# A change to a kernel

A Trainium2 kernel in raw Bass. Each change is traced through the code before it is run; then its result is given, and at the end why.

## The inputs

From the reference program:

~~~python
kernel_name = 'mk_xattn_ffn_d2_seqx_r8_1c0767'
~~~

The reference program's inputs, by name, type and shape:

~~~text
x: float32 [4, 256, 256]
ctx_512: float32 [4, 256, 64]
mask_SxS2_bk1: bool [256, 256]
mask_BxS2_bf0: bool [4, 256]
L0_xattn_W_k: float32 [64, 64]
L0_xattn_b_k: float32 [64]
L0_xattn_ln_gamma: float32 [256]
L0_xattn_ln_beta: float32 [256]
L0_ffn_gate_w: float32 [256, 8]
L0_ffn_w1: float32 [8, 256, 1024]
L0_ffn_b1: float32 [8, 1024]
L0_ffn_w2: float32 [8, 1024, 256]
L0_ffn_b2: float32 [8, 256]
L0_ffn_wd: float32 [8, 256, 32]
L0_ffn_wu: float32 [8, 32, 256]
L0_ffn_sw1: float32 [256, 1024]
L0_ffn_sb1: float32 [1024]
L0_ffn_sw2: float32 [1024, 256]
L0_ffn_sb2: float32 [256]
L0_ffn_swd: float32 [256, 32]
L0_ffn_swu: float32 [32, 256]
L1_xattn_Wq: float32 [64, 64]
L1_xattn_bq: float32 [64]
L1_xattn_Wk: float32 [64, 64]
L1_xattn_bk: float32 [64]
L1_ffn_lut: float32 [16]
L1_ffn_gate_idx: int32 [688, 256]
L1_ffn_up_idx: int32 [688, 256]
L1_ffn_down_idx: int32 [256, 688]
~~~

## The kernel

This version passes the check below. Parts that the changes do not touch are left out, as marked.

~~~python
from contextlib import ExitStack
import concourse.bass as bass
from concourse import mybir
F32 = mybir.dt.float32
F32R = mybir.dt.float32r
BF16 = mybir.dt.bfloat16
I32 = mybir.dt.int32
U32 = mybir.dt.uint32
U8 = mybir.dt.uint8
ALU = mybir.AluOpType
ACT = mybir.ActivationFunctionType
AX = mybir.AxisListType
P = 128
B, S, D = 4, 256, 256
NTOK = B * S
T = NTOK // P
HT = T // 2
DK = D // P
H = 64
E, TOPK, RANK = 8, 2, 32
HID = 1024
CAP = int(NTOK * 1.25 / E)
SLOTS = TOPK * CAP
NF = HID // P
STEPS = NF + 1
UNITS = E + 2
UTOK = NTOK // 2
AHEAD = 6
LAG = 2
RING = 3
INTER, LUTN = 688, 16
NG = -(-INTER // P)
LASTG = INTER - (NG - 1) * P
FULL = INTER - LASTG
GATE0, UP0, BOTH0, DOWN0 = 0, DK * FULL, 2 * DK * FULL, 2 * DK * FULL + DK * P
GRING, GLAG = 4, 3
LUTW = DOWN0 + NG * D
JOBS = E
JW = LUTW // JOBS
JOPS = 21
SHARE = 3
BIG = 1.0e6
LOWEST = -3.4028235e38
CONSTS = 9 + E
TOKEN = D + TOPK
ROW = TOKEN + 1
def program(nc, t):
    xbuf = t["xbuf"]
    ctx = ExitStack()
    with ctx:
        def sb(name, shape, dt=F32):
            return ctx.enter_context(nc.sbuf_tensor(name, shape, dt))
        def sem(name):
            return ctx.enter_context(nc.semaphore(name))
        ident = sb("ident", [P, P])
        before = sb("before", [P, P], BF16)
# ... lines 57 to 130 left out
        hb = [ctx.enter_context(nc.psum_tensor(f"hb{i}", [P, 512], F32)) for i in range(RING)]
        yb = [ctx.enter_context(nc.psum_tensor(f"yb{i}", [P, 512], F32)) for i in range(2)]
        tb = [ctx.enter_context(nc.psum_tensor(f"tb{i}", [P, 512], F32)) for i in range(2)]
        rb = ctx.enter_context(nc.psum_tensor("rb", [P, 512], F32))
# ... lines 135 to 163 left out
        bst_ok = sem("bst_ok")
# ... lines 165 to 204 left out
        mm2 = sem("mm2")
        third_mm = sem("third_mm")
        y_read = sem("y_read")
        shared_read = sem("shared_read")
        lk = sem("lk")
        nmr_ok = sem("nmr_ok")
# ... lines 211 to 222 left out
        def third(pack, src, q):
            return pack[src, :, q * 3 * D:(q + 1) * 3 * D].rearrange("p (s n) -> p s n", n=D)
        def blocks_of(shared):
            return UTOK // P if shared else SLOTS // P
        def hidden(s, shared, turn):
            if shared:
                at = turn * NF * SLOTS + s % RING * UTOK
                return h32[:, at:at + UTOK]
            at = (turn * NF + s) * SLOTS
            return h32[:, at:at + SLOTS]
        def product(r):
            return h32[:, r * 2 * S:r * 2 * S + S]
        def gate_of(r):
            return h32[:, r * 2 * S + S:(r + 1) * 2 * S]
        def u_is(u, n):
            return isinstance(u, int) and u == n
        def exp_rows(which, b):
            if b < 2:
                return sm[:, b, :, :]
            if which == 0:
                return scores[:, 2 * b:2 * b + 2, :]
            return xg[:, b - 2, 0:2, 0:S]
        def columns_of(shared):
            return UTOK if shared else SLOTS
        @block.sync
        def _(sp):
# ... lines 249 to 272 left out
            def refill(u, src, turn):
                for q in range(3):
                    sp.wait_ge(w_lo_ok, (u - 1) * STEPS + 3 * q + 3)
                    sp.dma_start(raw1[:, 3 * q:3 * q + 3, :], third(t["w1pack"], src, q)).then_inc(raw1_in[q], 16)
                if u_is(u, 2):
                    sp.wait_ge(mm2, STEPS)
                elif not u_is(u, 1):
                    sp.wait_ge(third_mm, u - 2)
                for q in range(3):
                    sp.dma_start(raw2[:, turn, 3 * q:3 * q + 3, :], third(t["w2pack"], src, q))\
                        .then_inc(raw2_in[turn][q], 16)
            def load_rows(u, turn, reused=True):
                rows = t["xbuf"][u - 1, :, :]
                sp.wait_ge(scattered, 16 * T * TOPK)
                if u_is(u, 1):
                    sp.wait_ge(sc_mm, B)
                if reused:
                    sp.wait_ge(wsel_ok, u - 2)
                sp.dma_start(xg[:, turn, 0:2, :], rows[0:2 * P, :].rearrange("(c p) d -> p c d", p=P))\
                    .then_inc(xg_in[turn], 16)
                sp.dma_start(xg[0:H, turn, 2, :], rows[2 * P:SLOTS, :]).then_inc(xg_in[turn], 16)
                sp.dma_start(xg[H:P, turn, 2, D:ROW], rows[2 * P:SLOTS, D:ROW]).then_inc(xg_in[turn], 16)
            def keep_x(half):
                ts = slice(HT * half, HT * half + HT)
                rows = t["xacc"][UTOK * half:UTOK * half + UTOK, :]
                sp.dma_start(rows.rearrange("(i p) d -> p i d", p=P), x[:, ts, :]).then_inc(x_kept, 16)
# ... lines 299 to 303 left out
            refill(2, 2, 0)
            sp.wait_ge(shared_read, 2)
            keep_x(0)
            def load_codes(job):
                sp.wait_ge(lk, job * JOPS - JOPS + 4)
                at = slice(job * JW, job * JW + JW) if isinstance(job, int) else bass.ds(job * JW, JW)
                sp.dma_start(idx32[:, :], t["idx"][:, at]).then_inc(idx_in, 16)
# ... lines 311 to 330 left out
        def _(gp):
# ... lines 332 to 365 left out
            done = {"vare": 0}
            def inv_std(stage, b, eps):
                ts = slice(2 * b, 2 * b + 2)
                gp.wait_ge(mv_ok[stage], 2 * b + 2)
                gp.tensor_scalar(vare[:, stage, ts], mv[:, stage, ts, 1], eps, None, ALU.add).then_inc(vare_ok, 1)
                done["vare"] += 1
                gp.wait_ge(vare_ok, done["vare"])
                gp.tensor_tensor(rstd[:, stage, ts], vare[:, stage, ts], minus_half[:, :], ALU.pow)\
                    .then_inc(rstd_ok[stage], 1)
            def split_lo(j, slot):
                gp.wait_ge(w_hi_ok, j + 1)
                gp.tensor_tensor(w_lo[:, slot, :], raw1[:, slot, :], w_hi[:, slot, :].bitcast(F32), ALU.subtract)\
                    .then_inc(w_lo_ok, 1)
            def gain(b):
                gp.wait_ge(sm_in, 2 * b + 2)
                both = exp_rows(0, b)
                gp.tensor_tensor(both, both, gamma[:, :].unsqueeze(1).broadcast_to([P, 2, S]), ALU.mult)\
                    .then_inc(gain_ok, 1)
            for b in range(B):
                inv_std(0, b, 1e-5)
            gp.wait_ge(ln_in, 32)
            for b in range(B):
                inv_std(1, b, S * 1e-6)
                split_lo(b, b)
                gain(b)
            inv_std(2, 0, 1e-5)
            inv_std(2, 1, 1e-5)
            for j in range(4, STEPS - 3):
                split_lo(j, j)
            inv_std(2, 2, 1e-5)
            inv_std(2, 3, 1e-5)
            for j in range(6, STEPS):
                split_lo(j, j)
            gp.wait_ge(xbuf_zero, 16 * E + 16)
            rows = t["xbuf"].rearrange("e s d -> (e s) d")
            def scatter(tile):
                for k in range(TOPK):
                    gp.indirect_dma_start(rows, bass.IndirectOffsetOnAxis(ap=put_i[:, tile, k:k + 1], axis=0),
                                          xn[:, tile, :], None, bounds_check=E * SLOTS - 1, oob_is_err=False)\
                        .then_inc(scattered, 16)
            for half in range(2):
                gp.wait_ge(put_ok, half + 1)
                gp.wait_ge(wtok_ok, half + 1)
                for tile in range(HT * half, HT * half + HT):
                    scatter(tile)
            gp.wait_ge(w_lo_ok, STEPS + SHARE)
            for j in range(STEPS + SHARE, STEPS + AHEAD):
                split_lo(j, j % STEPS)
            acc_third = t["xacc"].rearrange("r (h d) -> (r h) d", d=P)
            def scatter_y(u, turn):
                gp.wait_ge(slot_ok, u)
                if not u_is(u, 1):
                    gp.wait_ge(y_out[0], u * 32 - 32)
                    gp.wait_ge(y_out[1], u * 16 - 16)
                gp.wait_ge(y_read, u * 3)
                gp.wait_ge(x_kept, 32)
                for c in range(2):
                    gp.indirect_dma_start(t["xacc"], bass.IndirectOffsetOnAxis(ap=slot_i[:, turn, c:c + 1], axis=0),
                                          ysb[:, c, :], None, compute_op=ALU.add).then_inc(y_out[0], 16)
                gp.indirect_dma_start(acc_third, bass.IndirectOffsetOnAxis(ap=slot_i[:, turn, 2:3], axis=0),
                                      ysb[:, 2, 0:P], None, compute_op=ALU.add).then_inc(y_out[1], 16)
            def unit(u, turn):
                for s in range(STEPS):
                    split_lo(u * STEPS + s + AHEAD, (s + AHEAD) % STEPS)
                    if s == 2 and not u_is(u, 1):
                        scatter_y(u - 1, 1 - turn)
            for u in range(1, E + 1):
                unit(u, u % 2)
            for s in range(STEPS - AHEAD):
                split_lo((E + 1) * STEPS + s + AHEAD, s + AHEAD)
            scatter_y(E, 0)
            inv_std(3, 0, 1e-5)
            inv_std(3, 1, 1e-5)
            inv_std(4, 0, 1e-5)
            for n in range(B * NG):
                gp.wait_ge(prod_ok, n + 1)
                r = n % GRING
                gp.tensor_tensor(h_lo[:, r, 0:S], product(r), h_hi[:, r, 0:S].bitcast(F32), ALU.subtract)\
                    .then_inc(g_lo_ok, 1)
                if n == 1:
                    inv_std(4, 1, 1e-5)
                elif n == 3:
                    inv_std(3, 2, 1e-5)
                elif n == 4:
                    inv_std(3, 3, 1e-5)
                elif n == 8:
                    inv_std(4, 2, 1e-5)
                elif n == 13:
                    inv_std(4, 3, 1e-5)
        @block.tensor
        def _(pe):
            pe.wait_ge(ctx_in, 32)
            for n in range(2):
                pe.matmul(hb[n][0:H, :], projw[:, 0, :], ctxT[:, n * 512:(n + 1) * 512], start=True, stop=True)\
                    .then_inc(proj_mm, 1)
            pe.wait_ge(consts_ok, CONSTS)
            def transpose_p(b):
                pe.wait_ge(p_ok, 2 * b + 2)
                if b >= 2:
                    pe.wait_ge(pT_sb, b - 1)
                for i in range(2):
                    for k in range(2):
                        mm = pe.transpose(tb[b % 2][:, k * S + i * P:k * S + (i + 1) * P],
                                          xn[:, 2 * b + i, k * P:(k + 1) * P], ident[:, :])
                mm.then_inc(pT_mm, 1)
            def mix(b):
                pe.wait_ge(pT_sb, b + 1)
                pe.wait_ge(proj_sb, 3 + b)
                if b >= 2:
                    pe.wait_ge(outT_sb, b - 1)
                for k in range(2):
                    mm = pe.matmul(yb[b % 2][0:H, 0:S], kv[:, 2 * b + k, :], pT[:, b % 2, k, :],
                                   start=(k == 0), stop=(k == 1))
                mm.then_inc(outT_mm, 1)
            def similar(b):
                pe.wait_ge(outT_sb, b + 1)
                if b == RING:
                    pe.wait_ge(sm_in, 2)
                for i in range(2):
                    mm = pe.matmul(hb[b % RING][:, i * S:(i + 1) * S], outT[:, b % 2, i * P:(i + 1) * P],
                                   kvT[:, b * S:(b + 1) * S], start=True, stop=True)
                mm.then_inc(sim_mm, 1)
            def values(b):
                for j in (2 * b, 2 * b + 1):
                    mm = pe.matmul(hb[2][:, j * H:(j + 1) * H] if b == 0 else rb[:, j * H:(j + 1) * H],
                                   ctxT[:, j * P:(j + 1) * P], projw[:, 0, :], start=True, stop=True)
                mm.then_inc(proj_mm, 1)
            transpose_p(0)
            values(0)
            transpose_p(1)
            mix(0)
            values(1)
            similar(0)
            mix(1)
            transpose_p(2)
            values(2)
            similar(1)
            mix(2)
            transpose_p(3)
            values(3)
# ... lines 506 to 514 left out
            def score(b):
                pe.wait_ge(qk_sb, 4)
                if b == 3:
                    pe.wait_ge(sc_sb, 3)
                for i in range(2):
                    mm = pe.matmul(sc_banks[b][:, i * S:(i + 1) * S], qT[:, b // 2, b % 2, i * P:(i + 1) * P],
                                   kT[:, b * S:(b + 1) * S], start=True, stop=True)
                mm.then_inc(sc_mm, 1)
            score(0)
            score(1)
            def transpose_rows(rows, blocks, width):
                for k in range(DK):
                    for c in range(blocks):
                        n = min(P, width - c * P)
                        mm = pe.transpose(tb[k][:, c * P:c * P + n], rows(c)[0:n, k * P:(k + 1) * P],
                                          ident[0:n, 0:n])
                mm.then_inc(xT_mm, 1)
            def token_rows(half):
                pe.wait_ge(xn_ok, HT * half + HT)
                if half:
                    pe.wait_ge(xT_lo_ok, 1)
                transpose_rows(lambda c: xn[:, HT * half + c, :], HT, UTOK)
            def logits_of(half):
                pe.wait_ge(xT_lo_ok, half + 1)
                for n in range(2 * DK):
                    k, a = n % DK, (xT_hi, xT_lo)[n // DK]
                    mm = pe.matmul(lt_banks[half][:, :], gate_parts[:, k, :], a[:, half, k, :],
                                   start=(n == 0), stop=(n == 3))
                mm.then_inc(logitsT_mm, 1)
            def logits_rows(half):
                pe.wait_ge(logitsT_sb, half + 1)
                for j in range(HT):
                    at = (HT * half + j) * P
                    mm = pe.transpose(ct_banks[half][:, j * 2 * E:(j + 1) * 2 * E], logitsT[:, at:at + P],
                                      ident[0:2 * E, 0:2 * E])
                mm.then_inc(logits_mm, 1)
# ... lines 551 to 566 left out
            def first(g, u, s, shared, turn):
                pe.wait_ge(w_lo_ok, g + 1)
                if not isinstance(g, int) or g >= RING:
                    pe.wait_ge(h32_ok, g - RING + 1)
                n = columns_of(shared)
                terms = [(w, a, k) for k in range(DK) for w, a in ((w_hi, xT_hi), (w_lo, xT_hi), (w_hi, xT_lo))]
                for i, (w, a, k) in enumerate(terms):
                    mm = pe.matmul(hb[s % RING][:, 0:n], w[:, s, k * P:(k + 1) * P], a[:, turn, k, 0:n],
                                   start=(i == 0), stop=(i == len(terms) - 1))
                mm.then_inc(mm1, 1)
            def second(g, s, shared, turn, loads=None):
                if loads is not None and s % 3 == 0:
                    pe.wait_ge(raw2_in[turn][s // 3], loads)
                pe.wait_ge(h32_ok, g + 1)
                for c in range(blocks_of(shared)):
                    rows = slice(c * P, (c + 1) * P)
                    mm = pe.matmul(yb[c // 2][:, (c % 2) * D:(c % 2 + 1) * D],
                                   hidden(s, shared, turn)[:, rows] if s < NF else lowrank[:, rows],
                                   raw2[:, turn, s, :],
                                   start=(s == 0 and c % 2 == 0), stop=(s == STEPS - 1), skip_group_check=True)
                mm.then_inc(mm2, 1)
            def third_block(u, turn):
                if u_is(u, 1):
                    pe.wait_ge(shared_read, 2)
                else:
                    pe.wait_ge(y_read, u * 3 - 3)
                rows = slice(2 * P, SLOTS)
                for s in range(STEPS):
# ... lines 595 to 600 left out
            def unit(u, turn, shared=False, after_shared=False, rows=None):
                pe.wait_ge(xT_lo_ok, u + 2 if not shared or u else 1)
                loads = (u - turn) * 8 + 16
                for s in range(STEPS):
                    g = u * STEPS + s
                    first(g, u, s, shared, turn)
                    if s == LAG + 1:
                        if after_shared:
                            pe.wait_ge(shared_read, 2)
                        elif u_is(u, 0):
                            pe.wait_ge(sc_sb, 2)
                        elif shared:
                            pe.wait_ge(y_read, u * 3 - 3)
                        else:
                            pe.wait_ge(y_read, u * 3 - 4)
                        second(g - s, 0, shared, turn, loads)
                    if s > LAG:
                        second(g - LAG, s - LAG, shared, turn, loads)
                    elif s < LAG and (not isinstance(u, int) or u > 0):
                        second(g - LAG, STEPS + s - LAG, after_shared, 1 - turn)
                        if s == LAG - 1 and not after_shared:
                            third_block(u - 1, 1 - turn)
                    if rows is not None and s == 5:
                        rows(u + 1, 1 - turn)
                    if u_is(u, 0):
                        if s == 0:
                            logits_rows(0)
                            token_rows(1)
                            count(0)
                        elif s == 1:
                            logits_of(1)
                        elif s == 2:
                            logits_rows(1)
                        elif s == 3:
                            count(1)
                        elif s == 4:
                            score(2)
                        elif s == 5:
                            score(3)
            def expert_rows(u, turn):
                pe.wait_ge(xT_lo_ok, u + 1)
                if u_is(u, 1):
                    pe.wait_ge(sc_sb, B)
                if isinstance(u, int):
                    pe.wait_ge(xg_in[turn], 48 * ((u + 1) // 2))
                else:
                    pe.wait_ge(xg_in[turn], (u + turn) * 24)
                transpose_rows(lambda c: xg[:, turn, c, :], 3, SLOTS)
            def shared_rows(u, turn):
                pe.wait_ge(xT_lo_ok, u + 1)
                transpose_rows(lambda c: xn[:, 4 + c, :], 4, UTOK)
# ... lines 652 to 673 left out
            def gate_up(b, f):
                n = b * NG + f
                if n < GRING:
                    if n == GRING - 1:
                        pe.wait_ge(shared_read, 4)
                    pe.wait_ge(h32_ok, UNITS * STEPS)
                else:
# ... lines 681 to 692 left out
            def down(b, f):
                n = b * NG + f
                if n == NG:
                    pe.wait_ge(shared_read, 4)
                if f == 0 and b >= 2:
                    pe.wait_ge(x4_ok, b - 1)
                pe.wait_ge(g_lo_ok, n + 1)
                K = P if f < NG - 1 else LASTG
                for i in range(2):
                    for j, (h, w) in enumerate(((h_hi, gw_hi), (h_lo, gw_hi), (h_hi, gw_lo))):
                        at = DOWN0 + f * D
                        mm = pe.matmul(down_banks[b % 2][:, i * D:(i + 1) * D], h[0:K, n % GRING, i * P:(i + 1) * P],
                                       w[0:K, at:at + D], start=(f == 0 and i == 0 and j == 0),
                                       stop=(f == NG - 1 and j == 2), skip_group_check=True)
                mm.then_inc(down_mm, 1)
            pe.wait_ge(lk, JOBS * JOPS)
            transpose_x3(0)
            for n in range(B * NG + GLAG):
                if n < B * NG:
                    gate_up(n // NG, n % NG)
                if n >= GLAG:
                    down((n - GLAG) // NG, (n - GLAG) % NG)
                if n % NG == 4 and n // NG + 1 < B:
                    transpose_x3(n // NG + 1)
        @block.scalar
        def _(act):
            def copy(dst, src, scale=1.0):
                return act.activation(dst, src, ACT.Copy, scale=scale)
            def pT_copy(b):
                act.wait_ge(pT_mm, b + 1)
                if b >= 2:
                    act.wait_ge(outT_mm, b - 1)
                copy(pT[:, b % 2, :, :], tb[b % 2][:, :].rearrange("p (k s) -> p k s", k=2)).then_inc(pT_sb, 1)
            def outT_copy(b):
                act.wait_ge(outT_mm, b + 1)
                if b >= 2:
                    act.wait_ge(sim_mm, b - 1)
                copy(outT[:, b % 2, :], yb[b % 2][0:H, 0:S]).then_inc(outT_sb, 1)
            def exps(which, b):
                for i in range(2):
                    tile = 2 * b + i
                    act.wait_ge(nmx_ok, 2 * (which * B + b) + i + 1)
                    row = exp_rows(which, b)[:, i, :]
                    act.activation(row, row, ACT.Exp, bias=nmx[:, which, tile:tile + 1],
                                   scale=rstd[:, 3, tile:tile + 1] if which else 1.0, accum_out=esum[:, which, tile:tile + 1]).then_inc(exp_ok, 1)
            def split_hi(j, slot, u):
                act.wait_ge(raw1_in[slot // 3], u * 16 + 16)
                if not isinstance(j, int) or j >= STEPS:
                    act.wait_ge(mm1, j - STEPS + 1)
                copy(w_hi[:, slot, :], raw1[:, slot, :]).then_inc(w_hi_ok, 1)
            def standard_sim(b):
                act.wait_ge(nmr_ok, b + 1)
                for i in range(2):
                    tile = 2 * b + i
                    act.activation(exp_rows(0, b)[:, i, :], hb[b % RING][:, i * S:(i + 1) * S], ACT.Identity,
                                   bias=nmr[:, tile:tile + 1], scale=rstd[:, 1, tile:tile + 1]).then_inc(sm_in, 1)
# ... lines 749 to 755 left out
            def values_copy(b):
                act.wait_ge(proj_mm, 3 + b)
                bank = hb[2] if b == 0 else rb
                copy(kv[:, 2 * b:2 * b + 2, :],
                     bank[:, :].rearrange("p (t h) -> p t h", h=H)[:, 2 * b:2 * b + 2, :]).then_inc(proj_sb, 1)
# ... lines 761 to 773 left out
            standard_sim(1)
            exps(0, 0)
            outT_copy(3)
            split_hi(2, 2, 0)
            standard_sim(2)
            exps(0, 1)
            for n in range(4):
                act.wait_ge(qk_mm, n + 1)
# ... lines 782 to 786 left out
            standard_sim(3)
            exps(0, 2)
            for j in range(4, STEPS - 3):
                split_hi(j, j, 0)
            def score_copy(b):
                act.wait_ge(sc_mm, b + 1)
                copy(scores[:, 2 * b:2 * b + 2, :], sc_banks[b][:, :].rearrange("p (i s) -> p i s", i=2),
                     scale=float(H) ** -0.5).then_inc(sc_sb, 1)
            def rows_hi(count, turn, width):
                act.wait_ge(xT_mm, count)
                for k in range(DK):
                    copy(xT_hi[:, turn, k, 0:width], tb[k][:, 0:width]).then_inc(xT_hi_ok, 1)
            def logits_copy(half):
                act.wait_ge(logitsT_mm, half + 1)
                copy(logitsT[:, half * UTOK:(half + 1) * UTOK], lt_banks[half][0:2 * E, :]).then_inc(logitsT_sb, 1)
            def logits_exp(half):
                ts = slice(HT * half, HT * half + HT)
                act.wait_ge(ldiff_ok, half + 1)
                act.activation(lexp[:, ts, :], ldiff[:, ts, :], ACT.Exp).then_inc(lexp_ok, 1)
            score_copy(0)
            score_copy(1)
            exps(0, 3)
            rows_hi(1, 0, UTOK)
            logits_copy(0)
# ... lines 811 to 815 left out
            def gelu(u, g, s, shared, turn):
                n = columns_of(shared)
                act.wait_ge(mm1, g + 1)
                if shared:
                    if g >= RING:
                        act.wait_ge(mm2, g - RING + 1)
                elif s == 0 and not u_is(u, 1):
                    if u_is(u, 2):
                        act.wait_ge(mm2, STEPS)
                    else:
                        act.wait_ge(third_mm, u - 2)
                elif s == NF:
                    if u_is(u, 1):
                        act.wait_ge(mm2, STEPS)
                    else:
                        act.wait_ge(third_mm, u - 1)
                bank = hb[s % RING]
                if s < NF:
                    expert = 0 if shared else u
                    act.activation(hidden(s, shared, turn), bank[:, 0:n], ACT.Gelu, bias=b1[:, expert, s:s + 1])\
                        .then_inc(h32_ok, 1)
                else:
                    act.activation(lowrank[0:RANK, 0:n], bank[0:RANK, 0:n], ACT.Gelu).then_inc(h32_ok, 1)
            def read_y(u, g, turn):
                act.wait_ge(mm2, g)
                if not isinstance(u, int) or u > 1:
                    act.wait_ge(y_out[0], u * 32 - 32)
                act.wait_ge(wsel_ok, u)
                for c in range(2):
                    copy(ysb[:, c, :], yb[0][:, c * D:(c + 1) * D], scale=wsel[:, turn, c:c + 1]).then_inc(y_read, 1)
                act.wait_ge(third_mm, u)
                if not isinstance(u, int) or u > 1:
                    act.wait_ge(y_out[1], u * 16 - 16)
                copy(ysb[:, 2, 0:P], yb[1][:, 0:P], scale=wsel[:, turn, 2:3]).then_inc(y_read, 1)
            def unit(u, turn, shared=False, after_shared=False, width=0):
                for s in range(STEPS):
                    g = u * STEPS + s
                    gelu(u, g, s, shared, turn)
                    if u_is(u, 0):
                        if s == 1:
                            logits_copy(1)
                        elif s == 2:
                            logits_exp(1)
                        elif s in (5, 6):
                            score_copy(s - 3)
                    if s == 1 and not after_shared and (not isinstance(u, int) or u > 0):
                        read_y(u - 1, u * STEPS, 1 - turn)
                    next_unit = s + AHEAD >= STEPS
                    if not u_is(u, 0 if not next_unit else E + 1):
                        split_hi(g + AHEAD, (s + AHEAD) % STEPS, u + (s + AHEAD) // STEPS)
                    if s == 6 and width:
                        rows_hi(u + 3, 1 - turn, width)
                    if u_is(u, E + 1) and s == 7:
                        exps(1, 0)
            unit(0, 0, shared=True)
            rows_hi(3, 1, SLOTS)
            unit(1, 1, after_shared=True, width=SLOTS)
            with act.Fori(2, E - 1, 2) as u:
                unit(u, 0, width=SLOTS)
                unit(u + 1, 1, width=SLOTS)
            unit(E, 0, width=UTOK)
            unit(E + 1, 1, shared=True)
            def x3T_copy(b):
                act.wait_ge(x3T_mm, b + 1)
                if b >= 2:
                    act.wait_ge(gu_mm, (b - 1) * NG)
                copy(xT_hi[:, b % 2, :, 0:S], tb[b % 2][:, :].rearrange("p (k s) -> p k s", k=DK)).then_inc(x3T_hi, 1)
            x3T_copy(0)
            exps(1, 1)
            for n in range(B * NG):
                b, f = n // NG, n % NG
                if n == 9:
                    exps(1, 2)
                    exps(1, 3)
                act.wait_ge(gu_mm, n + 1)
                bank = ffn_banks[n % GRING]
                if f < NG - 1:
                    act.activation(gate_of(n % GRING), bank[:, 0:S], ACT.Silu).then_inc(silu_ok, 1)
                else:
                    act.activation(gate_of(n % GRING)[0:LASTG, :], bank[H:H + LASTG, 0:S], ACT.Silu).then_inc(silu_ok, 1)
                if f == 4 and b + 1 < B:
                    x3T_copy(b + 1)
        @block.vector
        def _(dve):
            n_bst = {"n": 0}
            n_sm = {"n": 0}
            def stats(stage, tile, src):
                dve.bn_stats(bst[:, tile, :], src).then_inc(bst_ok, 1)
                n_bst["n"] += 1
                dve.wait_ge(bst_ok, n_bst["n"])
                dve.bn_aggr(mv[:, stage, tile, :], bst[:, tile, :]).then_inc(mv_ok[stage], 1)
            def normalise(stage, tile, dst, src, done):
                dve.tensor_scalar(dst, src, mv[:, stage, tile, 0:1], rstd[:, stage, tile:tile + 1],
                                  ALU.subtract, ALU.mult).then_inc(done, 1)
            def own(ins):
                ins.then_inc(sm_step, 1)
                n_sm["n"] += 1
                dve.wait_ge(sm_step, n_sm["n"])
            lut_i = lut[:, :].bitcast(I32)
            low_byte = idx32[:, :].bitcast(U8).rearrange("p (n b) -> p n b", b=4)[:, :, 0]
            def lookup(job, slot):
                A, Q, C, U = (pick[:, i, :] for i in range(4))
                m1, m2, m3 = (bits[:, i, :] for i in range(3))
                at = slice(job * JW, job * JW + JW)
                def mask(m, n):
                    dve.tensor_scalar(m, low_byte, 1 << n, None, ALU.bitwise_and).then_inc(lk, 1)
                def pair(dst, n):
                    dve.tensor_scalar(dst, bit0[:, :], lut_x[:, n:n + 1], lut_i[:, 2 * n:2 * n + 1], ALU.bitwise_and,
                                      ALU.bitwise_xor).then_inc(lk, 1)
                def keep_or(dst, m, src):
                    dve.copy_predicated(dst, m, src).then_inc(lk, 1)
                def done(n):
                    dve.wait_ge(lk, job * JOPS + n)
                if slot == 0:
                    dve.wait_ge(idx_in, 16 * job + 16)
                    dve.tensor_scalar(bit0[:, :], idx32[:, :], 31, 31, ALU.logical_shift_left, ALU.arith_shift_right)\
                        .then_inc(lk, 1)
                    mask(m1, 1)
                elif slot == 1:
                    mask(m2, 2)
                    mask(m3, 3)
                    done(1)
                elif slot == 2:
                    pair(A, 0)
# ... lines 940 to 983 left out
            def first_stats(b):
                dve.wait_ge(x_in[b], 16)
                for tile in (2 * b, 2 * b + 1):
                    stats(0, tile, x[:, tile, :])
            def first_norm(b):
                dve.wait_ge(rstd_ok[0], b + 1)
                for tile in (2 * b, 2 * b + 1):
                    normalise(0, tile, xn[:, tile, 0:D], x[:, tile, :], p_ok)
# ... lines 992 to 1003 left out
            def sim_stats(b):
                dve.wait_ge(sim_mm, b + 1)
                for i in range(2):
                    stats(1, 2 * b + i, hb[b % RING][:, i * S:(i + 1) * S])
            def offsets(b):
                ts = slice(2 * b, 2 * b + 2)
                dve.wait_ge(rstd_ok[1], b + 1)
                dve.scalar_tensor_tensor(out=nmr[:, ts], in0=mv[:, 1, ts, 0], scalar=-1.0,
                                         in1=rstd[:, 1, ts], op0=ALU.mult, op1=ALU.mult).then_inc(nmr_ok, 1)
            def sim_rows(b):
                dve.wait_ge(gain_ok, b + 1)
                for i in range(2):
                    col = slice(2 * b + i, 2 * b + i + 1)
                    row = exp_rows(0, b)[:, i, :]
                    own(dve.tensor_tensor_reduce(row, row, beta[:, :], 1.0, LOWEST, ALU.add, ALU.max, mx[:, 0, col]))
                    dve.tensor_scalar(nmx[:, 0, col], mx[:, 0, col], -1.0, 0.0, ALU.mult, ALU.add).then_inc(nmx_ok, 1)
            def add_probs(which, b, stage, rows=(0, 1)):
                ts = slice(2 * b, 2 * b + 2)
                dve.wait_ge(exp_ok, 2 * (which * B + b) + 2)
                if rows[0] == 0:
                    own(dve.reciprocal(rsum[:, which, ts], esum[:, which, ts]))
                for i in rows:
                    tile = 2 * b + i
                    own(dve.scalar_tensor_tensor(out=x[:, tile, :], in0=exp_rows(which, b)[:, i, :],
                                                 scalar=rsum[:, which, tile:tile + 1], in1=x[:, tile, :],
                                                 op0=ALU.mult, op1=ALU.add))
                    stats(stage, tile, x[:, tile, :])
            def norm_x(stage, b, done):
                dve.wait_ge(rstd_ok[stage], b + 1)
                for tile in (2 * b, 2 * b + 1):
                    normalise(stage, tile, xn[:, tile, 0:D], x[:, tile, :], done)
            def rows_lo(count, turn, width):
                for k in range(DK):
                    dve.wait_ge(xT_hi_ok, (count - 1) * DK + k + 1)
                    ins = dve.tensor_tensor(xT_lo[:, turn, k, 0:width], tb[k][:, 0:width],
                                            xT_hi[:, turn, k, 0:width].bitcast(F32), ALU.subtract)
                ins.then_inc(xT_lo_ok, 1)
# ... lines 1041 to 1049 left out
            sim_rows(1)
            add_probs(0, 0, 2)
            sim_stats(3)
            offsets(3)
            sim_rows(2)
            add_probs(0, 1, 2)
            norm_x(2, 0, xn_ok)
            sim_rows(3)
            norm_x(2, 1, xn_ok)
            add_probs(0, 2, 2)
            rows_lo(1, 0, UTOK)
            add_probs(0, 3, 2)
            norm_x(2, 2, xn_ok)
            norm_x(2, 3, xn_ok)
            n_rt = {"n": 0}
            def rts(ins):
                ins.then_inc(rt, 1)
                n_rt["n"] += 1
            def rt_wait():
                dve.wait_ge(rt, n_rt["n"])
# ... lines 1070 to 1093 left out
                for k in range(TOPK):
                    rts(dve.tensor_scalar(base[:, ts, k:k + 1], topf[:, ts, k:k + 1], float(SLOTS), float(k * CAP),
                                          ALU.mult, ALU.add))
            def route(half):
                ts = slice(HT * half, HT * half + HT)
                dve.wait_ge(lexp_ok, half + 1)
                rts(dve.tensor_reduce(lrs[:, ts], lexp[:, ts, 0:E], AX.X, ALU.add))
                dve.wait_ge(counts_mm, half + 1)
                dve.wait_ge(onehot_ok, half + 1)
                rts(dve.tensor_tensor(poh[:, ts, :, :], onehot[:, ts, :, :],
                                      counts[half].rearrange("p (t k e) -> p t k e", t=HT, k=TOPK), ALU.mult))
                rt_wait()
                rts(dve.reciprocal(lrs[:, ts], lrs[:, ts]))
                rts(dve.tensor_reduce(pos[:, ts, :], poh[:, ts, :, :], AX.X, ALU.add))
                rt_wait()
                dve.tensor_tensor(xn[:, ts, D:TOKEN], lexp[:, ts, E:E + TOPK],
                                  lrs[:, ts].unsqueeze(2).broadcast_to([P, HT, TOPK]), ALU.mult).then_inc(wtok_ok, 1)
                rts(dve.tensor_scalar(over[:, ts, :], pos[:, ts, :], float(CAP), BIG, ALU.is_ge, ALU.mult))
                rts(dve.tensor_tensor(put_f[:, ts, :], pos[:, ts, :], base[:, ts, :], ALU.add))
                rt_wait()
                rts(dve.tensor_tensor(put_f[:, ts, :], put_f[:, ts, :], over[:, ts, :], ALU.add))
                rt_wait()
                dve.tensor_copy(put_i[:, ts, :], put_f[:, ts, :]).then_inc(put_ok, 1)
            choose(0)
            route(0)
            rows_lo(2, 1, UTOK)
            def build_mask(b):
                tiles = slice(2 * b, 2 * b + 2)
                dve.wait_ge(mask_in, 32)
                own(dve.tensor_tensor(mask_add[:, tiles, :], mask_u8[:, :, :],
                                      pad_u8[:, b, :].unsqueeze(1).broadcast_to([P, 2, S]), ALU.max))
                own(dve.tensor_reduce(dead[:, tiles], mask_add[:, tiles, :], AX.X, ALU.min))
                own(dve.tensor_scalar(mask_add[:, tiles, :], mask_add[:, tiles, :], -1.0e36, None, ALU.mult))
            def dead_rows():
                own(dve.tensor_scalar(dead[:, :], dead[:, :], 3.0e38, 1.0e10, ALU.mult, ALU.mult))
                own(dve.tensor_tensor(dead[:, :], dead[:, :], dead[:, :], ALU.subtract))
            def weights_of(u, turn):
                if not isinstance(u, int) or u > 1:
                    dve.wait_ge(y_read, u * 3 - 6)
                    dve.wait_ge(wsel_ok, u - 1)
                dve.wait_ge(xg_in[turn], u * 24 + 24 if turn else u * 24)
                dve.tensor_tensor(wrow[:, :, :], xg[:, turn, :, D:TOKEN], round_of[:, :, :], ALU.mult).then_inc(wr_ok, 1)
                if not u_is(u, 1) and not u_is(u, 2):
                    dve.wait_ge(y_out[0], u * 32 - 64)
                    dve.wait_ge(y_out[1], u * 16 - 32)
                dve.tensor_scalar(slot_i[:, turn, 0:2], xg[:, turn, 0:2, TOKEN], 1.0, None, ALU.subtract)
                dve.tensor_scalar(slot_i[:, turn, 2:3], xg[:, turn, 2, TOKEN:ROW], 2.0, third_at[:, 0:1], ALU.mult,
                                  ALU.add).then_inc(slot_ok, 1)
                dve.wait_ge(wr_ok, u)
                dve.tensor_reduce(wsel[:, turn, :], wrow[:, :, :], AX.X, ALU.add).then_inc(wsel_ok, 1)
            def unit(u, turn, shared=False, after_shared=False, width=0, extra=None):
                for s in range(STEPS):
                    if s == 6 and u_is(u, E + 1):
                        combined(0)
                        attend(0)
                    if s == 1 and after_shared:
                        add_shared(0)
                    if s == 6 and width:
                        rows_lo(u + 3, 1 - turn, width)
                        if width == SLOTS:
                            weights_of(u + 1, 1 - turn)
                    if extra is not None:
                        extra(s)
            def add_shared(half):
                dve.wait_ge(mm2, STEPS if half == 0 else UNITS * STEPS)
                for i in range(2):
                    ts = slice(4 * half + 2 * i, 4 * half + 2 * i + 2)
                    dve.scalar_tensor_tensor(out=x[:, ts, :], in0=yb[i][:, :].rearrange("p (c d) -> p c d", c=2),
                                             scalar=0.2, in1=x[:, ts, :], op0=ALU.mult, op1=ALU.add)\
                        .then_inc(shared_read, 1)
            def combined(b):
                dve.wait_ge(x_back[b], 16)
                for tile in (2 * b, 2 * b + 1):
                    stats(3, tile, x[:, tile, :])
            def attend(b):
                for i in range(2):
                    tile = 2 * b + i
                    own(dve.scalar_tensor_tensor(out=exp_rows(1, b)[:, i, :], in0=x[:, tile, :],
                                                 scalar=mv[:, 3, tile, 0:1], in1=scores[:, tile, :],
                                                 op0=ALU.subtract, op1=ALU.mult))
                ts = slice(2 * b, 2 * b + 2)
                for i in range(2):
                    col = slice(2 * b + i, 2 * b + i + 1)
                    row = exp_rows(1, b)[:, i, :]
                    own(dve.tensor_tensor_reduce(row, row, mask_add[:, 2 * b + i, :], 1.0, LOWEST, ALU.add, ALU.max,
                                                 mx[:, 1, col]))
                    own(dve.tensor_scalar(mx[:, 1, col], mx[:, 1, col], -1.0, dead[:, col], ALU.mult, ALU.add))
                dve.wait_ge(rstd_ok[3], b + 1)
                dve.tensor_tensor(nmx[:, 1, ts], mx[:, 1, ts], rstd[:, 3, ts], ALU.mult).then_inc(nmx_ok, 2)
            def w_lo_share(s):
                if STEPS - AHEAD <= s < STEPS - AHEAD + SHARE:
                    j = s + AHEAD
                    dve.wait_ge(w_hi_ok, j + 1)
                    dve.wait_ge(w_lo_ok, j)
                    dve.tensor_tensor(w_lo[:, j % STEPS, :], raw1[:, j % STEPS, :],
                                      w_hi[:, j % STEPS, :].bitcast(F32), ALU.subtract).then_inc(w_lo_ok, 1)
            def unit0_extra(s):
                w_lo_share(s)
                if s == 1:
                    choose(1)
                elif s == 2:
                    route(1)
            def codes_of(job):
                def extra(s):
                    lookup(job, 2 * s)
                    lookup(job, 2 * s + 1)
                return extra
            def tail(s):
                if s < B:
                    build_mask(s)
                if s == B:
                    dead_rows()
                if s == 7:
                    combined(1)
                    add_probs(1, 0, 4)
            unit(0, 0, shared=True, extra=unit0_extra)
            rows_lo(3, 1, SLOTS)
            weights_of(1, 1)
            unit(1, 1, after_shared=True, width=SLOTS, extra=codes_of(0))
            for u in range(2, E):
                unit(u, u % 2, width=SLOTS, extra=codes_of(u - 1))
            unit(E, 0, width=UTOK, extra=codes_of(E - 1))
            dve.wait_ge(shared_read, 2)
            unit(E + 1, 1, shared=True, extra=tail)
            norm_x(4, 0, x3n_ok)
            attend(1)
            def x3T_split(b):
                dve.wait_ge(x3T_hi, b + 1)
                dve.tensor_tensor(xT_lo[:, b % 2, :, 0:S], tb[b % 2][:, :].rearrange("p (k s) -> p k s", k=DK),
                                  xT_hi[:, b % 2, :, 0:S].bitcast(F32), ALU.subtract).then_inc(x3T_lo, 1)
            def finish(b):
                dve.wait_ge(down_mm, (b + 1) * NG)
                ts = slice(2 * b, 2 * b + 2)
                dve.tensor_tensor(x[:, ts, :], x[:, ts, :], down_banks[b % 2][:, :].rearrange("p (c d) -> p c d", c=2),
                                  ALU.add).then_inc(x4_ok, 1)
            x3T_split(0)
            for later in range(2, B):
                dve.wait_ge(x_back[later], 16)
            add_shared(1)
            for n in range(B * NG):
                b, f = n // NG, n % NG
                r = n % GRING
                dve.wait_ge(silu_ok, n + 1)
                if n >= GRING:
                    dve.wait_ge(down_mm, n - GRING + 1)
                K = P if f < NG - 1 else LASTG
                up = ffn_banks[r][0:K, S:2 * S] if f < NG - 1 else ffn_banks[r][0:K, 0:S]
                dve.tensor_tensor(h_hi[0:K, r, 0:S], gate_of(r)[0:K, :], up, ALU.mult)
                dve.tensor_tensor(product(r)[0:K, :], gate_of(r)[0:K, :], up, ALU.mult).then_inc(prod_ok, 1)
                if n == 0:
                    add_probs(1, 1, 4, (0,))
                elif n == 1:
                    add_probs(1, 1, 4, (1,))
                elif n == 2:
                    norm_x(4, 1, x3n_ok)
                elif n == 3:
                    dve.wait_ge(shared_read, 4)
                    combined(2)
                elif n == 4:
                    combined(3)
                elif n == 5:
                    attend(2)
                elif n == 6:
                    attend(3)
                elif n == 8:
                    add_probs(1, 2, 4)
                elif n == 9:
                    norm_x(4, 2, x3n_ok)
                elif n == 12:
                    add_probs(1, 3, 4, (0,))
                elif n == 13:
                    add_probs(1, 3, 4, (1,))
                elif n == 15:
                    norm_x(4, 3, x3n_ok)
                if f == 4 and b + 1 < B:
                    x3T_split(b + 1)
                if f == 3 and b > 0:
                    finish(b - 1)
            finish(B - 1)
def kernel(**inputs):
    import numpy as np
    import concourse.bacc as bacc
    from concourse.bass_utils import run_bass_kernel_spmd
    def arr(name):
        return np.ascontiguousarray(inputs[name])
    def lanes(a, n=P):
        return np.ascontiguousarray(np.broadcast_to(a, (n, *a.shape)))
    def stream(w1, w2, wd, wu, b2):
        first = w1.reshape(DK, P, NF, P).transpose(1, 2, 0, 3).reshape(P, NF, DK * P)
        second = w2.reshape(NF, P, D).transpose(1, 0, 2)
        low = np.concatenate([wd] * (P // RANK), axis=1).reshape(DK, P, P).transpose(1, 0, 2).reshape(P, 1, DK * P)
        up = np.concatenate([wu, wu, b2[None, :], np.zeros((P - 2 * RANK - 1, D), w1.dtype)])[:, None, :]
        return (np.concatenate([first, low], axis=1).reshape(P, STEPS * D),
                np.concatenate([second, up], axis=1).reshape(P, STEPS * D))
    ffn = {n: arr("L0_ffn_" + n) for n in
           ("w1", "b1", "w2", "b2", "wd", "wu", "sw1", "sb1", "sw2", "sb2", "swd", "swu", "gate_w")}
    units = [stream(ffn["sw1"], ffn["sw2"], ffn["swd"], ffn["swu"], ffn["sb2"])]\
        + [stream(*(ffn[n][e] for n in ("w1", "w2", "wd", "wu", "b2"))) for e in range(E)]
    w1pack, w2pack = (np.stack([pair[n] for pair in units]) for n in range(2))
    b1 = np.concatenate([ffn["sb1"][None, :], ffn["b1"]]).reshape(E + 1, NF, P).transpose(2, 0, 1)
    one = np.ones((1, NTOK), np.float32)
    ctxT = np.concatenate([arr("ctx_512").reshape(NTOK, H).T, one])
    projw = np.stack([np.concatenate([arr(w).T, arr(b)[None, :]]) for w, b in
                      (("L0_xattn_W_k", "L0_xattn_b_k"), ("L1_xattn_Wq", "L1_xattn_bq"), ("L1_xattn_Wk", "L1_xattn_bk"))],
                     axis=1)
    gate, up, down = (arr("L1_ffn_" + n + "_idx") for n in ("gate", "up", "down"))
    down_t = np.concatenate([down.T, np.zeros((NG * P - INTER, D), down.dtype)])
    cols = [a.T.reshape(DK, P, INTER).transpose(1, 0, 2) for a in (gate, up)]
    gap = np.zeros((P, DK, H - LASTG), gate.dtype)
    both = np.concatenate([cols[1][:, :, FULL:], gap, cols[0][:, :, FULL:], gap], axis=2)
    idx = np.concatenate([a[:, :, 0:FULL].reshape(P, DK * FULL) for a in cols] + [both.reshape(P, DK * P)]
                         + [down_t.reshape(NG, P, D).transpose(1, 0, 2).reshape(P, NG * D)], axis=1)
    arrays = {
        "x": arr("x"), "ctxT": ctxT, "projw": projw,
        "gamma": lanes(arr("L0_xattn_ln_gamma")), "beta": lanes(arr("L0_xattn_ln_beta")),
        "gate_w": ffn["gate_w"], "b1": b1, "w1pack": w1pack, "w2pack": w2pack,
        "idx": idx, "lut": lanes(arr("L1_ffn_lut")),
        "mask": arr("mask_SxS2_bk1"), "pad": lanes(arr("mask_BxS2_bf0")),
    }
    arrays = {n + "_dram": np.ascontiguousarray(a) for n, a in arrays.items()}
    nc = bacc.Bacc("TRN2", target_bir_lowering=False, num_devices=1)
    tensors = {n[:-5]: nc.dram_tensor(n, a.shape, mybir.dt.from_np(a.dtype), kind="ExternalInput").ap()
               for n, a in arrays.items()}
    tensors["xbuf"] = nc.dram_tensor("xbuf_dram", (E, SLOTS, ROW), F32).ap()
    tensors["xacc"] = nc.dram_tensor("xacc_dram", (NTOK + SLOTS, D), F32).ap()
    tensors["out"] = nc.dram_tensor("out_dram", (B, S, D), F32, kind="ExternalOutput").ap()
# ... lines 1320 to 1322 left out
~~~

## The check

Each version is built for the chip and then run in the instruction-level simulator with its race detector on. The run must end, and the outputs must be finite and agree with the reference within bounds. A version can fail by a data race, a semaphore race, a deadlock, NaN or inf, wrong values, a read of memory that it has not written, or a refusal by the build. The simulator fills memory that was never written with NaN and refuses most reads of bytes that still belong to an earlier tile. The race detector takes semaphore waits and drains, with what follows from them, as order. Queue order serves between TensorE's matmuls and transposes, except in the row-tile case below; on another engine it does not order a compute instruction's write after an earlier compute instruction's read, whatever the distance. It also counts as data races, when nothing orders them, two engines on one PSUM bank and 32-partition quadrant, reads included; two matmuls from different row tiles of one tiling mode into one bank and quadrant; and two Pool instructions in which different Q7 cores both read or both write the same 16 partitions, the cores being counted from each operand's start partition. A wait on an engine's compute instruction covers its earlier compute instructions. Most reads of SBUF or PSUM bytes last written under another tensor's name are refused, padding included.

## Change 1, to the kernel above

~~~diff
--- before.py
+++ after.py
@@ -417,11 +417,12 @@
                 if not u_is(u, 1):
                     gp.wait_ge(y_out[0], u * 32 - 32)
                     gp.wait_ge(y_out[1], u * 16 - 16)
-                gp.wait_ge(y_read, u * 3)
+                gp.wait_ge(y_read, u * 3 - 1)
                 gp.wait_ge(x_kept, 32)
                 for c in range(2):
                     gp.indirect_dma_start(t["xacc"], bass.IndirectOffsetOnAxis(ap=slot_i[:, turn, c:c + 1], axis=0),
                                           ysb[:, c, :], None, compute_op=ALU.add).then_inc(y_out[0], 16)
+                gp.wait_ge(y_read, u * 3)
                 gp.indirect_dma_start(acc_third, bass.IndirectOffsetOnAxis(ap=slot_i[:, turn, 2:3], axis=0),
                                       ysb[:, 2, 0:P], None, compute_op=ALU.add).then_inc(y_out[1], 16)
             def unit(u, turn):
@@ -431,26 +432,26 @@
                         scatter_y(u - 1, 1 - turn)
             for u in range(1, E + 1):
                 unit(u, u % 2)
-            for s in range(STEPS - AHEAD):
+            split_lo((E + 1) * STEPS + AHEAD, AHEAD)
+            scatter_y(E, 0)
+            for s in range(1, STEPS - AHEAD):
                 split_lo((E + 1) * STEPS + s + AHEAD, s + AHEAD)
-            scatter_y(E, 0)
             inv_std(3, 0, 1e-5)
             inv_std(3, 1, 1e-5)
             inv_std(4, 0, 1e-5)
+            inv_std(3, 2, 1e-5)
             for n in range(B * NG):
                 gp.wait_ge(prod_ok, n + 1)
                 r = n % GRING
                 gp.tensor_tensor(h_lo[:, r, 0:S], product(r), h_hi[:, r, 0:S].bitcast(F32), ALU.subtract)\
                     .then_inc(g_lo_ok, 1)
-                if n == 1:
+                if n == 0:
                     inv_std(4, 1, 1e-5)
-                elif n == 3:
-                    inv_std(3, 2, 1e-5)
-                elif n == 4:
+                elif n == 2:
                     inv_std(3, 3, 1e-5)
+                elif n == 5:
+                    inv_std(4, 2, 1e-5)
                 elif n == 8:
-                    inv_std(4, 2, 1e-5)
-                elif n == 13:
                     inv_std(4, 3, 1e-5)
         @block.tensor
         def _(pe):
@@ -865,8 +866,9 @@
                         split_hi(g + AHEAD, (s + AHEAD) % STEPS, u + (s + AHEAD) // STEPS)
                     if s == 6 and width:
                         rows_hi(u + 3, 1 - turn, width)
-                    if u_is(u, E + 1) and s == 7:
+                    if u_is(u, E + 1) and s == 6:
                         exps(1, 0)
+                        exps(1, 1)
             unit(0, 0, shared=True)
             rows_hi(3, 1, SLOTS)
             unit(1, 1, after_shared=True, width=SLOTS)
@@ -881,10 +883,9 @@
                     act.wait_ge(gu_mm, (b - 1) * NG)
                 copy(xT_hi[:, b % 2, :, 0:S], tb[b % 2][:, :].rearrange("p (k s) -> p k s", k=DK)).then_inc(x3T_hi, 1)
             x3T_copy(0)
-            exps(1, 1)
             for n in range(B * NG):
                 b, f = n // NG, n % NG
-                if n == 9:
+                if n == 5:
                     exps(1, 2)
                     exps(1, 3)
                 act.wait_ge(gu_mm, n + 1)
@@ -1143,9 +1144,9 @@
                 dve.tensor_reduce(wsel[:, turn, :], wrow[:, :, :], AX.X, ALU.add).then_inc(wsel_ok, 1)
             def unit(u, turn, shared=False, after_shared=False, width=0, extra=None):
                 for s in range(STEPS):
-                    if s == 6 and u_is(u, E + 1):
-                        combined(0)
-                        attend(0)
+                    if s in (5, 6) and u_is(u, E + 1):
+                        combined(s - 5)
+                        attend(s - 5)
                     if s == 1 and after_shared:
                         add_shared(0)
                     if s == 6 and width:
@@ -1204,7 +1205,6 @@
                 if s == B:
                     dead_rows()
                 if s == 7:
-                    combined(1)
                     add_probs(1, 0, 4)
             unit(0, 0, shared=True, extra=unit0_extra)
             rows_lo(3, 1, SLOTS)
@@ -1216,7 +1216,7 @@
             dve.wait_ge(shared_read, 2)
             unit(E + 1, 1, shared=True, extra=tail)
             norm_x(4, 0, x3n_ok)
-            attend(1)
+            add_probs(1, 1, 4, (0,))
             def x3T_split(b):
                 dve.wait_ge(x3T_hi, b + 1)
                 dve.tensor_tensor(xT_lo[:, b % 2, :, 0:S], tb[b % 2][:, :].rearrange("p (k s) -> p k s", k=DK),
@@ -1226,10 +1226,11 @@
                 ts = slice(2 * b, 2 * b + 2)
                 dve.tensor_tensor(x[:, ts, :], x[:, ts, :], down_banks[b % 2][:, :].rearrange("p (c d) -> p c d", c=2),
                                   ALU.add).then_inc(x4_ok, 1)
-            x3T_split(0)
             for later in range(2, B):
                 dve.wait_ge(x_back[later], 16)
             add_shared(1)
+            x3T_split(0)
+            combined(2)
             for n in range(B * NG):
                 b, f = n // NG, n % NG
                 r = n % GRING
@@ -1241,29 +1242,22 @@
                 dve.tensor_tensor(h_hi[0:K, r, 0:S], gate_of(r)[0:K, :], up, ALU.mult)
                 dve.tensor_tensor(product(r)[0:K, :], gate_of(r)[0:K, :], up, ALU.mult).then_inc(prod_ok, 1)
                 if n == 0:
-                    add_probs(1, 1, 4, (0,))
+                    add_probs(1, 1, 4, (1,))
                 elif n == 1:
-                    add_probs(1, 1, 4, (1,))
+                    attend(2)
                 elif n == 2:
                     norm_x(4, 1, x3n_ok)
+                    combined(3)
                 elif n == 3:
-                    dve.wait_ge(shared_read, 4)
-                    combined(2)
-                elif n == 4:
-                    combined(3)
+                    attend(3)
                 elif n == 5:
-                    attend(2)
-                elif n == 6:
-                    attend(3)
+                    add_probs(1, 2, 4)
+                elif n == 7:
+                    add_probs(1, 3, 4, (0,))
                 elif n == 8:
-                    add_probs(1, 2, 4)
-                elif n == 9:
+                    add_probs(1, 3, 4, (1,))
                     norm_x(4, 2, x3n_ok)
-                elif n == 12:
-                    add_probs(1, 3, 4, (0,))
-                elif n == 13:
-                    add_probs(1, 3, 4, (1,))
-                elif n == 15:
+                elif n == 11:
                     norm_x(4, 3, x3n_ok)
                 if f == 4 and b + 1 < B:
                     x3T_split(b + 1)
~~~

### Trace

1. The diff, hunk by hunk.
 - Pool `scatter_y`: the first wait drops to `y_read >= u*3 - 1`. `u*3` now stands before the third scatter only. Touches `ysb`, `y_out`, `xacc`.
 - Pool tail: `scatter_y(E, 0)` comes after one `split_lo`. `inv_std(3,2)` moves before the FFN loop. The others move to n = 0, 2, 5, 8.
 - ACT: `exps(1,0)` and `exps(1,1)` at s == 6 of unit 9. `exps(1,2)` and `exps(1,3)` at n == 5.
 - DVE unit 9: `combined`/`attend` for 0 and 1 at s = 5, 6. `add_probs(1,1,4,(0,))` goes before the loop.
 - DVE tail: `add_shared(1)`, then `x3T_split(0)`, then `combined(2)`. `wait_ge(shared_read, 4)` is removed and the loop steps are rescheduled.

2. Can the first two scatters read an unfinished `ysb`? `read_y` increments `y_read` for c=0, c=1 and the third block, in ACT order. At u=1 the thresholds are 2 and 3, at u=4 they are 11 and 12, at u=8 they are 23 and 24. All increments come from one engine, so 3u-1 means c=0 and c=1 are complete. The third scatter has its own wait of 3u. Overwrites of `ysb` still wait on `y_out[0]` and `y_out[1]`. The index tile is guarded by `slot_ok >= u`, whose increment is on the second of the two index instructions. Closed.

3. Does the earlier `scatter_y(8)` form a cycle? Pool issues split 87, then waits `y_read >= 24`. ACT supplies that in unit 9 at s=1, needing `mm2 >= 81` and `third_mm >= 8`, both from PE at s = 0 and 1. PE needs `w_lo_ok` up to 83 there, which does not need splits 88 or 89. Splits 88 and 89 follow the scatter and serve PE s = 7 and 8. No cycle.

4. ACT now blocks at s=6 on `nmx_ok` 9 to 12. DVE supplies these in `attend(0)` and `attend(1)` at s = 5 and 6. They need `x_back[0]`, `x_back[1]` and `rstd_ok[3] >= 2`. Pool reaches `inv_std(3,0)` and `inv_std(3,1)` after splits 88 and 89, whose `w_hi` ACT made at s = 1 and 2. The SP lines that load `x_back` are left out; the printed dependence is on the scatters, which precede. Masks are built at s = 0 to 3 and `dead_rows` at s = 4, both before s = 5, with own waits. Then `add_probs(1,0,4)` at s=7 has `exp_ok >= 10`. This closes on the printed lines.

5. Pool before the loop: `inv_std(4,0)` needs `mv_ok[4] >= 2`, supplied at DVE s=7. `inv_std(3,2)` needs `mv_ok[3] >= 6`, supplied by `combined(2)` before the DVE loop. `combined(2)` follows `add_shared(1)`, which waits `mm2 >= 90`. PE reaches 90 once ACT leaves s=6, with no need of Pool beyond split 89. `x3T_split(0)` waits `x3T_hi >= 1`, from ACT after unit 9. No cycle.

6. FFN loop trips.
 - n=0: DVE finishes `add_probs(1,1,...,(1,))`, so `mv_ok[4]` is 4 and Pool's `inv_std(4,1)` runs.
 - n=1: `attend(2)` uses `rstd_ok[3] >= 3`, done before Pool's loop.
 - n=2: `norm_x(4,1)` uses `rstd_ok[4] >= 2`, from Pool n=0. `combined(3)` makes `mv_ok[3]` 8 and Pool n=2 makes `rstd_ok[3]` 4.
 - n=3: `attend(3)` raises `nmx_ok` to 16.
 - n=5: ACT waits 13 to 16, runs four exps, then issues silu 5. DVE needs `silu_ok >= 6`, then adds batch 2, so Pool n=5 meets `mv_ok[4] >= 6`.
 - n=7 and 8: batch 3 raises `mv_ok[4]` to 8. `norm_x(4,2)` uses Pool n=5. Pool n=8 feeds `norm_x(4,3)` at n=11.
 PE wants batches 2 and 3 at n=10 and 16. The counts all meet.

7. Does the early `attend` overwrite live buffers? `exp_rows(1,2)` is `xg[:,0,0:2,0:S]` and `exp_rows(1,3)` is `xg[:,1,...]`. Their PE readers belong to units 8 and 7, before `mm2 >= 90`, which DVE waited for. `sm[:,1]` was last used in the first attention. Closed.

8. Who orders `x` between `add_shared(1)` and `combined(2)`? With half=1 and i=0, `add_shared` writes `out=x[:, ts, :]` with ts = 4:6, incrementing `shared_read` to 3; i=1 writes 6:8. Then comes `x3T_split(0)`, and `combined(2)` runs `stats(3, 4, x[:, 4, :])`. That `bn_stats` reads tile 4.
 The waits passed in between are `x3T_hi >= 1` and `x_back[2] >= 16`. `x_back[2]` was already met before `add_shared(1)`.
 Could `x3T_hi` imply the add? `transpose_x3` is partly left out. Before the change `x3T_split(0)` stood before `add_shared(1)` on DVE, so its signal must be reachable without that add. It gives no order.
 `bst_ok` is waited only after the first `bn_stats` has been issued, so it covers the tile 5 read but not the tile 4 read.

9. Did the old code have order there? At n=0, `add_probs(1,1,4,(0,))` contained `own(...)` waits on later DVE instructions, which cover the add. The explicit `wait_ge(shared_read, 4)` then stood directly before `combined(2)`. Both are now gone from that path: the `(0,)` part moved before `add_shared(1)` and the explicit wait was deleted. PE's own waits on `shared_read` at n=3 do not precede this read.

10. Does DVE queue order close it? The Trainium skill's VectorE page says the DRAIN does not make a same-engine read after write safe. It also reports that one intervening op removed the stale read in its measurement, and here two ops intervene. That is an observation about data on the chip. The check takes waits and drains as order and gives queue order to TensorE. How it treats a DVE read two instructions after the write is not spelled out, so some doubt stays.

11. Remaining places: `add_probs` with row `(1,)` uses `rsum` written under an `own` wait. `attend` reads `mv` of its second tile only after `own` on the first, which covers `bn_aggr`. `finish` is unchanged. No new operand has an illegal memory.

12. Forecast: semaphores and counts close, and no cycle appears. The fault met first is the `bn_stats` read of `x[:, 4, :]` against the `add_shared(1)` write, with no wait joining them. A data race is the likeliest outcome. A pass remains possible if the two intervening DVE instructions are accepted as order.

Verdict before the run: it fails with a data race (chance of passing: 36 in 100).

### Result

The version failed with a data race.

~~~text
RaceCondition: Single-core race (core 0)
READ(x) without proper synchronization with prior op WRITE(x) which is DVE instruction #437, but this READ is only synchronized with DVE instructions through #435.
Prior Instruction I-3734 : DVE TensorScalarPtr wait:S[mm2]>=90 out=[dt.float32@x_set+1024:[[2048, 128], [1, 512]]] in=[dt.float32@yb0_set:[[512, 128], [1, 512]], 0.2, dt.float32@x_set+1024:[[2048, 128], [1, 512]]] op0=AluOpType.mult reverse0=False op1=AluOpType.add reverse1=False apply_transpose=False is_tensor_scalar_addr=False is_scalar_tensor_tensor=True is_tensor_tensor_scan=False negate_second_output=False  update:S[shared_read]++1
Current Instruction I-3739 : DVE BNStats wait:S[x_back2]>=16 out=[dt.float32@bst_set+24:[[48, 128], [1, 6]]] in=[dt.float32@x_set+1024:[[2048, 128], [1, 256]]]  update:S[bst_ok]++1
~~~

## Trying a fix

Step 8 found it: the unsynchronised read I-3739 is `stats` on `x[:, 4, :]`, and the write I-3734, DVE #437, is `add_shared(1)` at i=0; coverage ends at #435. A repair must put `shared_read` before `combined(2)`; value 4 also covers `combined(3)`.

~~~diff
--- before.py
+++ after.py
@@ -1231,4 +1231,5 @@
             add_shared(1)
             x3T_split(0)
+            dve.wait_ge(shared_read, 4)
             combined(2)
             for n in range(B * NG):
~~~

Both halves of `add_shared` increment `shared_read` twice, so 4 arrives from instructions already issued and cannot form a cycle. It completes the writes of tiles 4 to 7 before either `combined` reads them. The rescheduled loop counts close on the printed code. The remaining risk is a second race that the first hid, likely one resting on left-out buffer or bank assignments, so a pass is expected but not certain. Chance of passing: 86 in 100.

The patched version passed the check.

The pass confirms that the missing completion order before `combined(2)` was the fault, and no second race showed; the patched version was not run on a chip. The patch cures the fault and keeps the whole reschedule. Count 3 would cover tiles 4 and 5, so 4 also holds the read for the second half of the add. The try's "must put `shared_read` before `combined(2)`" is too strict: any completion wait or drain that covers DVE #437 before the first `bn_stats` of `combined(2)` would give the same order. No other printed place needs mending.

## Why change 1 failed

The rule comes from the check's message: DVE issue order does not serve as order for a read after a write, even with two instructions between. Before the change, `dve.wait_ge(shared_read, 4)` directly in front of `combined(2)` protected these lines, and so did the `own` waits at `n == 0` and `n == 1`.

On a chip, harm is unlikely, not run: the Trainium skill's VectorE page measured that one intervening DVE op removes the stale read, and two stand here. The same page says that the DRAIN does not make such a read safe, so the wait is the sound form.

The trace in hindsight. The forecast was right. Steps 8 and 9 decided it.

Step 10 miscounts in "a DVE read two instructions after the write": two instructions intervene, so the read is the third DVE instruction after the write.

The doubt left in steps 10 and 12, whether intervening DVE instructions count as order, is settled for the check: they do not. The patched version showed no second fault, and its pass supports the closed counts of steps 2 to 6 and the buffer uses of step 7. Steps 4 and 8 touch left-out lines (the `x_back` loads, `transpose_x3`); step 8 got round its gap through the old order.

To carry over. When a reschedule on VectorE deletes a semaphore wait or moves a read ahead of instructions that waited, look for a completion wait or a drain that covers each producer before its new first reader; intervening instructions did not count as order here.
